# A change to a kernel

A Trainium2 kernel in raw Bass. Each change is traced through the code before it is run; then its result is given, and at the end why.

## The inputs

From the reference program:

~~~python
kernel_name = 'mk_conv_preact_d4_conv_nchw2048_r2_3e54d6'
~~~

The reference program's inputs, by name, type and shape:

~~~text
x: float32 [4, 1024, 32, 32]
L0_conv_cfc_w: float32 [1024, 3]
L0_conv_bn_w: float32 [1024]
L0_conv_bn_b: float32 [1024]
L1_conv_cfc_w: float32 [1024, 3]
L1_conv_bn_w: float32 [1024]
L1_conv_bn_b: float32 [1024]
L2_conv_cfc_w: float32 [1024, 3]
L2_conv_bn_w: float32 [1024]
L2_conv_bn_b: float32 [1024]
L3_conv_conv_w: float32 [1024, 1024, 1, 9]
L3_conv_conv_b: float32 [1024]
L3_conv_prelu_a: float32 []
~~~

## The kernel

This version passes the check below. Parts that the changes do not touch are left out, as marked.

~~~python
import concourse.bass as bass
from concourse import mybir
from contextlib import ExitStack
import itertools
def gated_norm_and_column_scan_kernel(nc, x_cols, w_t, gate_params, conv_bias, prelu_slope, out_cols):
    fp32 = mybir.dt.float32
    fp32r = mybir.dt.float32r
    bf16 = mybir.dt.bfloat16
    fp16 = mybir.dt.float16
    i32 = mybir.dt.int32
    ALU = mybir.AluOpType
    ACT = mybir.ActivationFunctionType
    AX = mybir.AxisListType
    P, CT, COLS, NH = x_cols.shape
    N = 4
    H = NH // N
    C = CT * P
    PIX = H * COLS
    LAYERS = gate_params.shape[1]
    GROUP = C // 32
    NSTAT = 3
    MEDIAN_RANK = C * NSTAT // 2 - 1
    GN_EPS = 1e-5
    FIRST_PULL, FIRST_SPAN = 0.703952253, 2.38924456
    THIRD = 0.375
    BN_DIV = 1.0 / (1.0 + 1e-5) ** 0.5
    HALF = C // 2
    STEPS = 2 * (COLS - 1)
    SEARCH_LO, SEARCH_WIDTH = -149 / 256, 2.0
    MARKS = 8
    SHARES = P // (N * MARKS)
    ROUNDS = 8
    STEP = [SEARCH_WIDTH / MARKS ** (k + 1) for k in range(ROUNDS)]
    MARKED = N * MARKS
    TERMS = MARKED + 2
    VALUES = NSTAT * CT
    EACH = VALUES // SHARES // 2 * P
    COUNT_LIMIT = 2 * MEDIAN_RANK + 0.5 - SHARES * EACH
    BIG = 1e30
    COPY_COL = COLS - 4
    WARM_UPS = 16
    ctx = ExitStack()
    with ctx:
        def sb(name, shape, dt=fp32):
            return ctx.enter_context(nc.sbuf_tensor(name, shape, dt))
        def pb(name, shape, dt=fp32):
            return ctx.enter_context(nc.psum_tensor(name, shape, dt))
        def sem(name):
            return ctx.enter_context(nc.semaphore(name))
        x_sb = sb("x_sb", [P, CT, COLS, NH])
        pairing = ExitStack()
        pairs = pairing.enter_context(nc.sbuf_tensor("pairs", [P, 4 * C + P], fp32))
        pairing.close()
        w_hi = sb("w_hi", [P, CT, C], fp32r)
        landing = ExitStack()
        w_raw = landing.enter_context(nc.sbuf_tensor("w_raw", [P, CT, C], fp32))
# ... lines 57 to 59 left out
        ident = sb("ident", [P, P])
        a_scale = sb("a_scale", [P, N, CT])
        a_shift = sb("a_shift", [P, N, CT])
        g_scale = sb("g_scale", [P, N, CT])
        g_shift = sb("g_shift", [P, N, CT])
        bias = sb("bias", [P, CT])
        neg_bias = sb("neg_bias", [P, CT])
        slope = sb("slope", [P, 1])
        neg_slope = sb("neg_slope", [P, 1])
        scratch = ExitStack()
        def tmp(name, shape, dt=fp32):
            return scratch.enter_context(nc.sbuf_tensor(name, shape, dt))
        bn_parts = tmp("bn_parts", [P, CT, N, 2, 6])
        half_max = tmp("half_max", [P, 2, N, CT])
        last_max = tmp("last_max", [P, N])
        mean_div = tmp("mean_div", [P, N, CT])
        mean_var = tmp("mean_var", [P, N, CT, 2])
        cent = tmp("cent", [P, 1 + NSTAT, N, CT])
        grown = tmp("grown", [P, 2, N, CT])
        unit = tmp("unit", [P, N, NSTAT, CT])
# ... lines 80 to 98 left out
        below = tmp("below", [P, ROUNDS], fp16)
# ... lines 100 to 116 left out
        act_buf = sb("act_buf", [P, HALF])
        both_scale = sb("both_scale", [P, N, CT])
        both_shift = sb("both_shift", [P, N, CT])
        spreading = ExitStack()
        ps_values = spreading.enter_context(nc.psum_tensor("ps_values", [P, 2 * 512], fp32))
        spreading.close()
        ps_prods = pb("ps_prods", [P, 2 * HALF])
        ps_prod = [ps_prods[:, c * HALF:(c + 1) * HALF] for c in range(2)]
        ps_turns = pb("ps_turns", [P, 2 * 512])
        ps_turn = [ps_turns[:, r * 512:(r + 1) * 512] for r in range(2)]
        ps_below = pb("ps_below", [P, 2 * 512])
        ps_group = pb("ps_group", [P, 512])
# ... lines 129 to 132 left out
        ps_second = pb("ps_second", [P, 512])
        ps_var = ps_second[:, 0:N * CT]
        ps_mid = ps_second[:, 64:64 + P]
        ps_med = ps_second[:, 256:256 + N]
        ps_lows = ps_second[:, 384:384 + N]
        ps_warm = ps_below[:, 0:512]
        x_loaded = [[sem(f"x_loaded{ct}_{b}") for b in range(2)] for ct in range(CT)]
        act_summed = sem("act_summed")
        act_shift_done = sem("act_shift_done")
        scale_ready = sem("scale_ready")
        pairs_added = sem("pairs_added")
        pairs_read = sem("pairs_read")
        means_summed = sem("means_summed")
        params_loaded = sem("params_loaded")
        folded = sem("folded")
        masks_started = sem("masks_started")
        masks_ready = sem("masks_ready")
        w_loaded = [sem(f"w_loaded{ct}") for ct in range(CT)]
        w_hi_done = sem("w_hi_done")
        w_lo_done = sem("w_lo_done")
        dve_link = sem("dve_link")
        means_asked = sem("means_asked")
# ... lines 155 to 157 left out
        consts_ready = sem("consts_ready")
# ... lines 159 to 178 left out
        product_done = sem("product_done")
        raw_copied = sem("raw_copied")
        transposed = sem("transposed")
        biased = sem("biased")
        negated = sem("negated")
        above_added = sem("above_added")
        column_added = sem("column_added")
        hi_written = sem("hi_written")
        state_ready = sem("state_ready")
        a_state_read = sem("a_state_read")
        norm_scaled = sem("norm_scaled")
        norm_ready = sem("norm_ready")
# ... lines 191 to 201 left out
        W_THIRDS = 3 * CT
        MASKS = 4
        CONSTS = 11 + 2 * (ROUNDS - 1)
        def w_third(tile, q):
            return tile[:, q // 3, q % 3 * C // 3:(q % 3 + 1) * C // 3]
        def over_rows(v, cts=CT):
            return v[:, :, :].rearrange("p n c -> p c n").unsqueeze(3).broadcast_to([P, cts, N, H])
        def column(w, ct0=0, cts=CT):
            return x_sb[:, ct0:ct0 + cts, bass.ds(w, 1), :].rearrange("p c w m -> p c (w m)")
        def by_image(col):
            return col.rearrange("p c (n h) -> p c n h", n=N)
        waste = [t[:, :].rearrange("p (w h) -> p w h", w=COLS) for t in (ps_prods, ps_turns)]
        def vector_images(ct):
            return N if ct == CT - 1 else 0
        SUMMED = range(1, CT - 1)
        ps_sums = [ps_below[:, r * 512:(r + 1) * 512] for r in range(2)]
        pair_sums = pairs[:, 0:4 * C].rearrange("p (r b w m) -> p r b w m", r=2, b=2, w=COLS // 4)
        ident_mean = pairs[:, 4 * C:4 * C + P]
        act_passes = 1 + sum((1 if ct in SUMMED else 2) * (N - vector_images(ct)) for ct in range(CT))
        def copies(k):
            pair = x_sb[:, k, COPY_COL:COPY_COL + 2, :].rearrange("p w m -> p (w m)")
            each = unit[:, :, k, :].rearrange("p n c -> p c n").unsqueeze(3).broadcast_to([P, CT, N, MARKS])
            return pair.rearrange("p (c n j) -> p c n j", n=N, j=MARKS), each
        def copied(t):
            return x_sb[:, t // 2, COPY_COL + t % 2, :]
# ... lines 227 to 231 left out
        stage_col = stage[:, :].rearrange("p (c m) -> p c m", c=CT)
        @block.sync
        def _(sp):
            for ct in range(CT):
                for b in range(2):
                    cols = slice(b * COLS // 2, (b + 1) * COLS // 2)
                    sp.dma_start(x_sb[:, ct, cols, :], x_cols[:, ct, cols, :]).then_inc(x_loaded[ct][b], 16)
            for ct in range(CT):
                sp.dma_start(w_raw[:, ct, :], w_t[:, ct, :]).then_inc(w_loaded[ct], 16)
            sp.wait_ge(spread_high, LAYERS)
            sp.dma_start(x_sb[:, :, COPY_COL:COLS, :], x_cols[:, :, COPY_COL:COLS, :]).then_inc(x_back, 16)
            sp.wait_ge(state_ready, 4)
            sp.dma_start(stage_col, x_cols[:, :, COLS - 1, :]).then_inc(x_again, 16)
            with sp.Fori(0, COLS - 2) as b:
                w = COLS - 1 - b
                sp.compute_val(w)
                sp.wait_ge(out_ready, b + 1)
                sp.dma_start(stage_col, x_cols[:, :, bass.ds(w - 1, 1), :].rearrange("p c w m -> p c (w m)"))\
                    .then_inc(x_again, 16)
                sp.dma_start(out_cols[bass.ds(w, 1)].rearrange("w p (c m) -> p c (w m)", c=CT), column(w))\
                    .then_inc(out_stored, 16)
            sp.wait_ge(out_ready, COLS - 1)
            sp.dma_start(out_cols[1].rearrange("p (c m) -> p c m", c=CT), column(1)).then_inc(out_stored, 16)
            for q in range(4):
                pair = slice(2 * q, 2 * q + 2)
                sp.wait_ge(column_added, (STEPS - 1) * 4 + q + 5)
                sp.dma_start(out_cols[0].rearrange("p (c m) -> p c m", c=CT)[:, pair, :], column(0, 2 * q, 2))\
                    .then_inc(out_stored, 16)
            sp.wait_ge(out_stored, (COLS + 3) * 16)
        @block.gpsimd
        def _(pool):
            pool.memset(ident[:, :], 0.0).then_inc(masks_started, 1)
            pool.memset(group_ones[:, :], 1.0 / GROUP).then_inc(masks_started, 1)
            pool.memset(ones_bf[:, :], 1.0).then_inc(masks_ready, 1)
            pool.memset(ones[:, :], 1.0).then_inc(masks_ready, 1)
            pool.wait_ge(masks_started, 2)
            pool.affine_select(out=ident[:, :], in_=ident[:, :], compare_op=ALU.not_equal, fill=1.0,
                               base=0, pattern=[[-1, P]], channel_multiplier=1).then_inc(masks_ready, 1)
            quads = P // GROUP
            by_group = group_ones[:, :].rearrange("p (q c) -> p q c", q=quads)
            pool.affine_select(out=by_group, in_=by_group, compare_op=ALU.is_ge, fill=0.0,
                               base=0, pattern=[[-GROUP, quads], [0, GROUP]], channel_multiplier=1)\
                .then_inc(masks_started, 1)
            pool.wait_ge(masks_started, 3)
            pool.affine_select(out=by_group, in_=by_group, compare_op=ALU.is_ge, fill=0.0,
                               base=GROUP - 1, pattern=[[GROUP, quads], [0, GROUP]], channel_multiplier=-1)\
                .then_inc(masks_ready, 1)
            pool.wait_ge(masks_ready, MASKS)
            pool.memset(eights[:, :], 1.0).then_inc(masks_started, 1)
# ... lines 281 to 320 left out
            for k in range(ROUNDS - 1):
                pool.tensor_scalar(moves[:, k, 0:MARKED].rearrange("p (n j) -> p n j", n=N),
                                   own[:, 0:N].unsqueeze(2).broadcast_to([P, N, MARKS]), STEP[k], 0.0,
                                   ALU.mult, ALU.add).then_inc(consts_ready, 1)
                pool.tensor_scalar(moves[:, k, MARKED + 1:TERMS], places[:, 0:1], STEP[k + 1] - STEP[k], 0.0,
                                   ALU.mult, ALU.add).then_inc(consts_ready, 1)
            firsts = ident[:, 0:MARKED].rearrange("p (n j) -> p n j", n=N)[:, :, 0]
            pool.tensor_scalar(ident_mean, ident[:, :], 1.0 / PIX, 0.0, ALU.mult, ALU.add).then_inc(scale_ready, 1)
            for ct in SUMMED:
                for b in range(2):
                    pool.wait_ge(x_loaded[ct][b], 16)
                    if ct - SUMMED[0] >= 2:
                        pool.wait_ge(pairs_read, 2 * (ct - SUMMED[0] - 2) + b + 1)
                    lower, upper = (slice(COLS // 4 * q, COLS // 4 * (q + 1)) for q in (2 * b, 2 * b + 1))
                    pool.tensor_tensor(pair_sums[:, ct % 2, b, :, :], x_sb[:, ct, lower, :], x_sb[:, ct, upper, :], ALU.add)\
                        .then_inc(pairs_added, 1)
            pool.wait_ge(params_loaded, 48)
            pool.tensor_scalar(neg_bias[:, :], bias[:, :], -1.0, 0.0, ALU.mult, ALU.add).then_inc(folded, 1)
            pool.tensor_scalar(neg_slope[:, :], slope[:, :], -1.0, 0.0, ALU.mult, ALU.add).then_inc(folded, 1)
            for layer in range(LAYERS):
                pool.tensor_scalar(params[:, layer, NSTAT, :], params[:, layer, NSTAT, :], BN_DIV, 0.0,
# ... lines 342 to 348 left out
            def split_low():
                for q in itertools.islice(w_thirds, 1):
                    pool.wait_ge(w_hi_done, q // 3 + 1)
                    pool.tensor_tensor(w_third(w_lo, q), w_third(w_raw, q), w_third(w_hi, q).bitcast(fp32), ALU.subtract)\
                        .then_inc(w_lo_done, 1)
# ... lines 354 to 365 left out
        def _(act):
# ... lines 367 to 372 left out
            def plane_sum(plane, func, out, **affine):
                nonlocal passes
                if passes >= 2:
                    act.wait_ge(act_summed, passes - 1)
                act.activation(waste[passes % 2][:, 0:plane.shape[1], :], plane, func,
                               accum_out=out, **affine).then_inc(act_summed, 1)
                passes += 1
            def plane_of(n, ct):
                return x_sb[:, ct, :, n * H:(n + 1) * H]
            for ct in range(CT - 1):
                for b in range(2):
                    act.wait_ge(x_loaded[ct][b], 16)
                mine = range(vector_images(ct), N)
                if ct in SUMMED:
                    act.wait_ge(means_summed, ct - SUMMED[0] + 1)
                else:
                    for n in mine:
                        plane_sum(plane_of(n, ct), ACT.Copy, mean_var[:, n, ct, 0:1], scale=1.0 / PIX)
                act.wait_ge(act_summed, passes)
                act.activation(mean_div[:, mine[0]:N, ct], mean_var[:, mine[0]:N, ct, 0], ACT.Copy,
                               scale=-PIX ** -0.5).then_inc(act_shift_done, 1)
                act.wait_ge(act_shift_done, ct + 1)
                for n in mine:
                    plane_sum(plane_of(n, ct), ACT.Square, mean_var[:, n, ct, 1:2], scale=PIX ** -0.5,
                              bias=mean_div[:, n, ct:ct + 1])
            w_tiles = iter(range(CT))
            def split_high(count):
                for ct in itertools.islice(w_tiles, count):
                    act.wait_ge(w_loaded[ct], 16)
                    act.activation(w_hi[:, ct, :], w_raw[:, ct, :], ACT.Copy).then_inc(w_hi_done, 1)
            def count_signs(layer, k):
                with nc.allow_low_precision(reason="whole numbers up to 384 are exact in float16"):
                    act.activation(act_signs, ps_halves[0], ACT.Sign, bias=moves[:, k, MARKED:MARKED + 1], scale=-1.0,
                                   accum_out=balance[:, k:k + 1]).then_inc(act_counted, 1)
            split_high(3)
            act.wait_ge(consts_ready, CONSTS)
            for layer in range(LAYERS):
                act.wait_ge(unit_ready, 2 * layer + 1)
                act.activation(*copies(1), ACT.Copy).then_inc(act_copied, 1)
                act.wait_ge(spread_low, layer + 1)
                if layer > 0:
# ... lines 414 to 424 left out
            def copy_raw(i, c, r, bank=None):
                half = slice(r * 256, r * 256 + 256)
                act.wait_ge(column_added, i * 4 + (2 * c + r + 3))
                act.activation(act_buf[:, half], ps_prod[c if bank is None else bank][:, half], ACT.Copy)                    .then_inc(raw_copied, 1)
            def biased_sides(i, c, r):
                act.wait_ge(transposed, i * 4 + (2 * c + r + 1))
                for j in range(2):
                    ct = 4 * c + 2 * r + j
                    last = act.activation(act_buf[:, (2 * r + j) * P:(2 * r + j + 1) * P],
                                          ps_turn[r][:, j * P:(j + 1) * P], ACT.Identity,
                                          bias=bias[:, ct:ct + 1])
                last.then_inc(biased, 1)
                for j in range(2):
                    ct = 4 * c + 2 * r + j
                    last = act.activation(ps_below[:, r * 512 + j * P:r * 512 + (j + 1) * P],
                                          ps_turn[r][:, j * P:(j + 1) * P], ACT.Relu,
                                          bias=neg_bias[:, ct:ct + 1], scale=-1.0)
                last.then_inc(negated, 1)
# ... lines 443 to 449 left out
            final = STEPS - 1
            act.wait_ge(product_done, final * 2 + 1)
            for r in range(2):
                copy_raw(final, 0, r)
            for r in range(2):
                biased_sides(final, 0, r)
            for r in range(2):
                act.wait_ge(product_done, final * 2 + 2 + r)
                copy_raw(final, 1, r, bank=1 - r)
                biased_sides(final, 1, r)
        @block.tensor
        def _(pe):
            pe.wait_ge(masks_ready, MASKS)
            pe.wait_ge(consts_ready, CONSTS)
            def keep_warm(count, bank):
                for _ in range(count):
                    pe.matmul(bank[:, :], ones_bf[:, :], ones_bf[:, :].unsqueeze(1).broadcast_to([P, 4, P]), start=True, stop=True)
            pe.wait_ge(x_loaded[0][1], 16)
            keep_warm(10, ps_group)
            pe.wait_ge(scale_ready, 1)
            for ct in SUMMED:
                if ct - SUMMED[0] >= 2:
                    pe.wait_ge(means_summed, ct - SUMMED[0] - 1)
                for b in range(2):
                    pe.wait_ge(pairs_added, 2 * (ct - SUMMED[0]) + b + 1)
                    for q in range(2):
                        last = pe.matmul(ps_sums[ct % 2], ident_mean, pair_sums[:, ct % 2, b, 4 * q:4 * q + 4, :],
                                         start=(b == 0 and q == 0), stop=(b == 1 and q == 1))
                    last.then_inc(pairs_read, 1)
            pe.wait_ge(act_summed, act_passes - 2)
            keep_warm(11, ps_warm)
            flat = "p n c -> p (n c)"
            for layer in range(LAYERS + 1):
                pe.wait_ge(means_asked, layer + 1)
                if layer == 0:
                    pe.matmul(ps_means, group_ones[:, :], cent[:, 1, :, :].rearrange(flat), start=True, stop=True)\
# ... lines 486 to 509 left out
                def over_lanes(counts, k):
                    return counts[:, k:k + 1].broadcast_to([P, P])
# ... lines 512 to 540 left out
            def unit_products(c, k, between=None, part=None, low=None):
                cols = slice(0, HALF) if part is None else slice(part * 256, part * 256 + 256)
                out = ps_prod[0 if part else c][:, cols]
                w_cols = slice(c * HALF + cols.start, c * HALF + cols.stop)
                pe.matmul(out, s_hi[:, k, :], w_hi[:, k, w_cols], start=(k == 0), stop=False)
                if between:
                    between()
                pe.matmul(out, s_hi[:, k, :], w_lo[:, k, w_cols], start=False, stop=False)
                if low:
                    low()
                return pe.matmul(out, s_lo[:, k, :], w_hi[:, k, w_cols],
                                 start=False, stop=(k == CT - 1))
            def turn(r, copies):
                pe.wait_ge(raw_copied, copies)
                for j in range(2):
                    q = 2 * r + j
                    last = pe.transpose(ps_turn[r][:, j * P:(j + 1) * P], act_buf[:, q * P:(q + 1) * P], ident[:, :])
                last.then_inc(transposed, 1)
            def scan_step(i):
                for k in range(4):
                    if k % 2 == 0:
                        pe.wait_ge(state_ready, i * 4 + (k // 2 + 1))
                    if k == 1:
                        unit_products(0, k, lambda: turn(0, i * 4 - 1))
                        turn(1, i * 4)
                    else:
                        unit_products(0, k)
                for k in range(2):
                    unit_products(1, k)
                for k in range(4, CT):
                    if k % 2 == 0:
                        pe.wait_ge(state_ready, i * 4 + (k // 2 + 1))
                    last = unit_products(0, k)
                last.then_inc(product_done, 1)
                unit_products(1, 2)
                unit_products(1, 3, lambda: turn(0, i * 4 + 1)).then_inc(a_state_read, 1)
                turn(1, i * 4 + 2)
                for k in range(4, CT):
                    last = unit_products(1, k)
                last.then_inc(product_done, 1)
            def first_step():
                pe.wait_ge(first_high, 1)
                unit_products(0, 0, low=lambda: pe.wait_ge(first_ready, 1))
                unit_products(1, 0)
                pe.wait_ge(state_ready, 1)
                unit_products(0, 1)
                unit_products(1, 1)
                pe.wait_ge(state_ready, 2)
                for k in range(2, 4):
                    unit_products(0, k)
                pe.wait_ge(state_ready, 3)
                for k in range(4, 6):
                    unit_products(0, k)
                pe.wait_ge(state_ready, 4)
                for k in range(6, CT):
                    last = unit_products(0, k)
                last.then_inc(product_done, 1)
                unit_products(1, 2)
                unit_products(1, 3, lambda: turn(0, 1)).then_inc(a_state_read, 1)
                turn(1, 2)
                for k in range(4, CT):
                    last = unit_products(1, k)
                last.then_inc(product_done, 1)
            def final_step(i):
# ... lines 605 to 623 left out
                for k in range(6, CT):
                    last = unit_products(1, k, part=0)
                last.then_inc(product_done, 1)
                for k in range(5):
                    unit_products(1, k, part=1)
                turn(0, i * 4 + 3)
                for k in range(5, CT):
                    last = unit_products(1, k, part=1)
                last.then_inc(product_done, 1)
                turn(1, i * 4 + 4)
            first_step()
            scan_step(1)
            with pe.Fori(2, STEPS - 2, 2) as i:
# ... lines 637 to 641 left out
        def _(dve):
            links = [0]
            def mark(ins):
                links[0] += 1
                ins.then_inc(dve_link, 1)
                return links[0]
            def after(count):
                dve.wait_ge(dve_link, count)
            def link(ins):
                after(mark(ins))
            def rsqrt_seed(out, a):
                return dve.tensor_scalar(out.bitcast(i32), a.bitcast(i32), -0.5, float(0x5F1FFFF9), ALU.mult, ALU.add)
            def rsqrt_steps(out, a, u, v):
                link(dve.scalar_tensor_tensor(v, u, -THIRD * FIRST_PULL, a, ALU.mult, ALU.mult))
                link(dve.scalar_tensor_tensor(out, v, THIRD * FIRST_PULL * FIRST_SPAN, out, ALU.add, ALU.mult))
                link(dve.tensor_tensor(u, out, out, ALU.mult))
                link(dve.scalar_tensor_tensor(v, u, -1.0 / THIRD ** 2, a, ALU.mult, ALU.mult))
                link(dve.scalar_tensor_tensor(u, v, 10.0 / 3.0, v, ALU.add, ALU.mult))
                link(dve.scalar_tensor_tensor(out, u, 5.0, out, ALU.add, ALU.mult))
            group_var, plane_var = var[:, 0, :, :], var[:, 1, :, :]
            group_rstd, plane_rstd = rstd[:, 0, :, :], rstd[:, 1, :, :]
            def plane_tops(ct, cols, out):
                return dve.tensor_reduce(out, x_sb[:, ct, cols, :].rearrange("p w (n h) -> p n w h", n=N), AX.XY, ALU.max)
            def plane_means(ct):
                first = vector_images(ct)
                dve.wait_ge(pairs_read, 2 * (ct - SUMMED[0]) + 2)
                dve.tensor_reduce(mean_var[:, first:N, ct, 0],
                                  ps_sums[ct % 2].rearrange("p (w n h) -> p n w h", w=4, n=N)[:, first:N, :, :],
                                  AX.XY, ALU.add).then_inc(means_summed, 1)
            for ct in range(CT):
                for b in range(2):
                    dve.wait_ge(x_loaded[ct][b], 16)
                    cols = slice(b * COLS // 2, (b + 1) * COLS // 2)
                    if b == 0 and ct == CT - 1:
                        plane_means(ct - 1)
                    for n in range(vector_images(ct)):
                        last = dve.bn_stats(bn_parts[:, ct, n, b, :], x_sb[:, ct, cols, n * H:(n + 1) * H])
                    if b == 1 and vector_images(ct):
                        link(last)
                        for n in range(vector_images(ct)):
                            dve.bn_aggr(mean_var[:, n, ct, :], bn_parts[:, ct, n, :, :].rearrange("p b s -> p (b s)"))
                    if b == 1 and ct == CT - 1:
                        cols = slice(COLS // 2, 7 * COLS // 8)
                    last = plane_tops(ct, cols, half_max[:, b, :, ct])
                    if b == 0 and 1 < ct < CT - 1:
                        plane_means(ct - 1)
            link(last)
            dve.wait_ge(act_summed, act_passes)
            dve.tensor_copy(cent[:, 1, :, :], mean_var[:, :, :, 0]).then_inc(means_asked, 1)
            halves = mark(dve.tensor_tensor(cent[:, 2, :, :], half_max[:, 0, :, :], half_max[:, 1, :, :], ALU.max))
            dve.tensor_scalar(plane_var, mean_var[:, :, :, 1], PIX / (PIX - 1.0), 1e-30, ALU.mult, ALU.max)
            rest = mark(plane_tops(CT - 1, slice(7 * COLS // 8, COLS), last_max[:, :]))
            after(halves)
            after(rest)
            link(dve.tensor_tensor(cent[:, 2, :, CT - 1], cent[:, 2, :, CT - 1], last_max[:, :], ALU.max))
            def layer_constants():
                dve.memset(a_scale[:, :, :], 1.0)
                dve.memset(a_shift[:, :, :], 0.0)
                dve.wait_ge(masks_ready, MASKS)
                dve.wait_ge(consts_ready, CONSTS)
                dve.wait_ge(params_loaded, 48)
                dve.wait_ge(folded, 2 * LAYERS + 2)
                added = mark(dve.tensor_tensor(fold[:, :], ident[0:2 * N, 0:N], ident[0:2 * N, N:2 * N], ALU.add))
                dve.tensor_copy(cube[:, :, NSTAT, :],
                                params[:, 0, NSTAT + 1, :].unsqueeze(1).broadcast_to([P, N, CT]))
                after(added)
                dve.tensor_scalar(fold[:, :], fold[:, :], -0.5, None, ALU.mult)
# ... lines 709 to 822 left out
            def norm_column(w, count):
                dve.tensor_tensor(by_image(column(w)), by_image(column(w)), over_rows(g_scale), ALU.mult)\
                    .then_inc(norm_scaled, 1)
                dve.wait_ge(norm_scaled, count + 1)
                dve.tensor_tensor(by_image(column(w)), by_image(column(w)), over_rows(g_shift), ALU.add)\
                    .then_inc(norm_ready, 1)
            def state_high(pair, ct0, nth):
                dve.wait_ge(column_added, nth)
                dve.tensor_scalar(s_hi[:, ct0:ct0 + 2, :], pair, 1.0, None, ALU.mult)\
                    .then_inc(hi_written, 1)
            def state_low(pair, ct0, nth):
                dve.wait_ge(hi_written, nth - 4)
                dve.tensor_tensor(s_lo[:, ct0:ct0 + 2, :], pair,
                                  s_hi[:, ct0:ct0 + 2, :].bitcast(fp32), ALU.subtract).then_inc(state_ready, 1)
            def scan_step(i, w, last=False):
                for c in range(2):
                    def add_above(r):
                        y = act_buf[:, r * 256:(r + 1) * 256].rearrange("p (c m) -> p c m", c=2)
                        col = column(w, 4 * c + 2 * r, 2)
                        dve.wait_ge(biased, i * 4 + (2 * c + r + 1))
                        dve.scalar_tensor_tensor(col, y, 0.0, col, ALU.max, ALU.add).then_inc(above_added, 1)
                    def add_below(r):
                        below = ps_below[:, r * 512:r * 512 + 256].rearrange("p (c m) -> p c m", c=2)
                        col = column(w, 4 * c + 2 * r, 2)
                        dve.wait_ge(above_added, i * 4 + (2 * c + r + 1))
                        dve.wait_ge(negated, i * 4 + (2 * c + r + 1))
                        dve.scalar_tensor_tensor(col, below, neg_slope[:, 0:1], col, ALU.mult, ALU.add)\
                            .then_inc(column_added, 1)
                    nth = i * 4 + (2 * c + 5)
                    add_above(0)
                    add_below(0)
                    add_above(1)
                    if not last:
                        if c == 0:
                            dve.wait_ge(a_state_read, i + 1)
                        state_high(column(w, 4 * c, 2), 4 * c, nth)
                        state_low(column(w, 4 * c, 2), 4 * c, nth)
                    add_below(1)
                    if not last:
                        state_high(column(w, 4 * c + 2, 2), 4 * c + 2, nth + 1)
                        state_low(column(w, 4 * c + 2, 2), 4 * c + 2, nth + 1)
            def gated_column(nth):
                dve.wait_ge(x_again, nth * 16)
                dve.tensor_tensor(by_image(stage_col), by_image(stage_col), over_rows(a_scale), ALU.mult)\
                    .then_inc(out_scaled, 1)
                dve.wait_ge(out_scaled, nth)
                dve.tensor_tensor(by_image(stage_col), by_image(stage_col), over_rows(a_shift), ALU.add)\
                    .then_inc(out_shifted, 1)
            def output_column(w, nth, pairs):
                dve.wait_ge(state_ready, pairs)
                dve.wait_ge(out_shifted, nth)
                dve.tensor_tensor(column(w), column(w), stage_col, ALU.add).then_inc(out_ready, 1)
# ... lines 875 to 892 left out
            for q in range(1, 4):
                first_state(2 * q, 2, column_added, q + 1).then_inc(state_ready, 1)
            dve.wait_ge(x_back, 16)
            norm_column(1, 0)
            dve.wait_ge(norm_ready, 1)
            scan_step(0, 1)
            norm_column(2, 1)
            dve.tensor_tensor(both_scale[:, :, :], g_scale[:, :, :], a_scale[:, :, :], ALU.add)
            link(dve.tensor_tensor(both_shift[:, :, :], g_shift[:, :, :], a_shift[:, :, :], ALU.add))
            dve.tensor_tensor(by_image(column(0)), by_image(column(0)), over_rows(both_scale), ALU.mult)\
                .then_inc(kept_scaled, 1)
            dve.wait_ge(kept_scaled, 1)
            dve.tensor_tensor(by_image(column(0)), by_image(column(0)), over_rows(both_shift), ALU.add)\
                .then_inc(first_gated, 1)
            with dve.Fori(1, COLS - 2) as i:
                dve.wait_ge(norm_ready, i + 1)
                scan_step(i, i + 1)
                norm_column(i + 2, i + 1)
            dve.wait_ge(norm_ready, COLS - 1)
            scan_step(COLS - 2, COLS - 1)
            gated_column(1)
# ... lines 914 to 922 left out
def kernel(x, L0_conv_cfc_w, L0_conv_bn_w, L0_conv_bn_b, L1_conv_cfc_w, L1_conv_bn_w, L1_conv_bn_b,
# ... lines 924 to 929 left out
    p, ct = 128, c // 128
# ... lines 931 to 938 left out
    bias = np.ascontiguousarray(by_tile(L3_conv_conv_b)[:, 0, :])
# ... lines 940 to 942 left out
    args = [nc.dram_tensor(name, a.shape, mybir.dt.from_np(a.dtype), kind="ExternalInput").ap()
            for name, a in arrays.items()]
    out = nc.dram_tensor("out_cols", (w, p, ct * n * h), mybir.dt.float32, kind="ExternalOutput").ap()
# ... lines 946 to 949 left out
~~~

## The check

Each version is built for the chip and then run in the instruction-level simulator with its race detector on. The run must end, and the outputs must be finite and agree with the reference within bounds. A version can fail by a data race, a semaphore race, a deadlock, NaN or inf, wrong values, a read of memory that it has not written, or a refusal by the build. The simulator fills memory that was never written with NaN and refuses most reads of bytes that still belong to an earlier tile.

## Change 1, to the kernel above

~~~diff
--- before.py
+++ after.py
@@ -69,11 +69,12 @@
         scratch = ExitStack()
         def tmp(name, shape, dt=fp32):
             return scratch.enter_context(nc.sbuf_tensor(name, shape, dt))
-        bn_parts = tmp("bn_parts", [P, CT, N, 2, 6])
+        pilot = tmp("pilot", [P, N, CT])
         half_max = tmp("half_max", [P, 2, N, CT])
         last_max = tmp("last_max", [P, N])
         mean_div = tmp("mean_div", [P, N, CT])
-        mean_var = tmp("mean_var", [P, N, CT, 2])
+        squares_mean = tmp("squares_mean", [P, N, CT])
+        apart = tmp("apart", [P, 2, N, CT])
         cent = tmp("cent", [P, 1 + NSTAT, N, CT])
         grown = tmp("grown", [P, 2, N, CT])
         unit = tmp("unit", [P, N, NSTAT, CT])
@@ -136,6 +137,8 @@
         ps_med = ps_second[:, 256:256 + N]
         ps_lows = ps_second[:, 384:384 + N]
         ps_warm = ps_below[:, 0:512]
+        ps_last_below = [ps_group[:, 0:P], ps_second[:, 0:P]]
+        ps_last_above = [t[:, 0:P] for t in ps_turn]
         x_loaded = [[sem(f"x_loaded{ct}_{b}") for b in range(2)] for ct in range(CT)]
         act_summed = sem("act_summed")
         act_shift_done = sem("act_shift_done")
@@ -143,6 +146,7 @@
         pairs_added = sem("pairs_added")
         pairs_read = sem("pairs_read")
         means_summed = sem("means_summed")
+        pilot_ready = sem("pilot_ready")
         params_loaded = sem("params_loaded")
         folded = sem("folded")
         masks_started = sem("masks_started")
@@ -182,6 +186,7 @@
         biased = sem("biased")
         negated = sem("negated")
         above_added = sem("above_added")
+        last_raised = sem("last_raised")
         column_added = sem("column_added")
         hi_written = sem("hi_written")
         state_ready = sem("state_ready")
@@ -211,13 +216,11 @@
         def by_image(col):
             return col.rearrange("p c (n h) -> p c n h", n=N)
         waste = [t[:, :].rearrange("p (w h) -> p w h", w=COLS) for t in (ps_prods, ps_turns)]
-        def vector_images(ct):
-            return N if ct == CT - 1 else 0
-        SUMMED = range(1, CT - 1)
-        ps_sums = [ps_below[:, r * 512:(r + 1) * 512] for r in range(2)]
+        PILOT_COL = COLS // 4
+        ps_sums = [ps_below[:, r * 512:r * 512 + NH] for r in range(2)]
         pair_sums = pairs[:, 0:4 * C].rearrange("p (r b w m) -> p r b w m", r=2, b=2, w=COLS // 4)
         ident_mean = pairs[:, 4 * C:4 * C + P]
-        act_passes = 1 + sum((1 if ct in SUMMED else 2) * (N - vector_images(ct)) for ct in range(CT))
+        act_passes = 1 + N * CT
         def copies(k):
             pair = x_sb[:, k, COPY_COL:COPY_COL + 2, :].rearrange("p w m -> p (w m)")
             each = unit[:, :, k, :].rearrange("p n c -> p c n").unsqueeze(3).broadcast_to([P, CT, N, MARKS])
@@ -267,6 +270,8 @@
             pool.wait_ge(masks_started, 2)
             pool.affine_select(out=ident[:, :], in_=ident[:, :], compare_op=ALU.not_equal, fill=1.0,
                                base=0, pattern=[[-1, P]], channel_multiplier=1).then_inc(masks_ready, 1)
+            pool.wait_ge(masks_ready, 3)
+            pool.tensor_scalar(ident_mean, ident[:, :], 1.0 / PIX, 0.0, ALU.mult, ALU.add).then_inc(scale_ready, 1)
             quads = P // GROUP
             by_group = group_ones[:, :].rearrange("p (q c) -> p q c", q=quads)
             pool.affine_select(out=by_group, in_=by_group, compare_op=ALU.is_ge, fill=0.0,
@@ -325,15 +330,20 @@
                 pool.tensor_scalar(moves[:, k, MARKED + 1:TERMS], places[:, 0:1], STEP[k + 1] - STEP[k], 0.0,
                                    ALU.mult, ALU.add).then_inc(consts_ready, 1)
             firsts = ident[:, 0:MARKED].rearrange("p (n j) -> p n j", n=N)[:, :, 0]
-            pool.tensor_scalar(ident_mean, ident[:, :], 1.0 / PIX, 0.0, ALU.mult, ALU.add).then_inc(scale_ready, 1)
-            for ct in SUMMED:
+            def pair_add(ct, b, w0, count):
+                lower, upper = (slice(COLS // 4 * q + w0, COLS // 4 * q + w0 + count) for q in (2 * b, 2 * b + 1))
+                pool.tensor_tensor(pair_sums[:, ct % 2, b, w0:w0 + count, :], x_sb[:, ct, lower, :], x_sb[:, ct, upper, :],
+                                   ALU.add).then_inc(pairs_added, 1)
+            for ct in range(1, CT):
                 for b in range(2):
                     pool.wait_ge(x_loaded[ct][b], 16)
-                    if ct - SUMMED[0] >= 2:
-                        pool.wait_ge(pairs_read, 2 * (ct - SUMMED[0] - 2) + b + 1)
-                    lower, upper = (slice(COLS // 4 * q, COLS // 4 * (q + 1)) for q in (2 * b, 2 * b + 1))
-                    pool.tensor_tensor(pair_sums[:, ct % 2, b, :, :], x_sb[:, ct, lower, :], x_sb[:, ct, upper, :], ALU.add)\
-                        .then_inc(pairs_added, 1)
+                    if ct >= 3:
+                        pool.wait_ge(pairs_read, 2 * (ct - 2) + b + 1)
+                    if ct == CT - 1 and b == 1:
+                        pair_add(ct, b, 0, COLS // 8)
+                        pair_add(ct, b, COLS // 8, COLS // 8)
+                    else:
+                        pair_add(ct, b, 0, COLS // 4)
             pool.wait_ge(params_loaded, 48)
             pool.tensor_scalar(neg_bias[:, :], bias[:, :], -1.0, 0.0, ALU.mult, ALU.add).then_inc(folded, 1)
             pool.tensor_scalar(neg_slope[:, :], slope[:, :], -1.0, 0.0, ALU.mult, ALU.add).then_inc(folded, 1)
@@ -379,21 +389,14 @@
                 passes += 1
             def plane_of(n, ct):
                 return x_sb[:, ct, :, n * H:(n + 1) * H]
-            for ct in range(CT - 1):
+            for ct in range(CT):
+                act.wait_ge(pilot_ready, ct + 1)
+                act.activation(mean_div[:, :, ct], pilot[:, :, ct], ACT.Copy, scale=-PIX ** -0.5 / H).then_inc(act_shift_done, 1)
+                act.wait_ge(act_shift_done, ct + 1)
                 for b in range(2):
                     act.wait_ge(x_loaded[ct][b], 16)
-                mine = range(vector_images(ct), N)
-                if ct in SUMMED:
-                    act.wait_ge(means_summed, ct - SUMMED[0] + 1)
-                else:
-                    for n in mine:
-                        plane_sum(plane_of(n, ct), ACT.Copy, mean_var[:, n, ct, 0:1], scale=1.0 / PIX)
-                act.wait_ge(act_summed, passes)
-                act.activation(mean_div[:, mine[0]:N, ct], mean_var[:, mine[0]:N, ct, 0], ACT.Copy,
-                               scale=-PIX ** -0.5).then_inc(act_shift_done, 1)
-                act.wait_ge(act_shift_done, ct + 1)
-                for n in mine:
-                    plane_sum(plane_of(n, ct), ACT.Square, mean_var[:, n, ct, 1:2], scale=PIX ** -0.5,
+                for n in range(N):
+                    plane_sum(plane_of(n, ct), ACT.Square, squares_mean[:, n, ct:ct + 1], scale=PIX ** -0.5,
                               bias=mean_div[:, n, ct:ct + 1])
             w_tiles = iter(range(CT))
             def split_high(count):
@@ -453,32 +456,45 @@
                 copy_raw(final, 0, r)
             for r in range(2):
                 biased_sides(final, 0, r)
-            for r in range(2):
-                act.wait_ge(product_done, final * 2 + 2 + r)
-                copy_raw(final, 1, r, bank=1 - r)
-                biased_sides(final, 1, r)
+            act.wait_ge(product_done, final * 2 + 2)
+            copy_raw(final, 1, 0, bank=1)
+            biased_sides(final, 1, 0)
+            act.wait_ge(product_done, final * 2 + 3)
+            act.wait_ge(column_added, final * 4 + 6)
+            for j in range(2):
+                part = slice((2 + j) * P, (3 + j) * P)
+                act.activation(act_buf[:, part], ps_prod[0][:, part], ACT.Copy).then_inc(raw_copied, 1)
+            for j in range(2):
+                act.wait_ge(transposed, final * 4 + 4 + j)
+                act.activation(ps_below[:, 512 + j * P:512 + (j + 1) * P], ps_last_below[j], ACT.Relu,
+                               bias=neg_bias[:, CT - 2 + j:CT - 1 + j], scale=-1.0).then_inc(negated, 1)
         @block.tensor
         def _(pe):
-            pe.wait_ge(masks_ready, MASKS)
-            pe.wait_ge(consts_ready, CONSTS)
             def keep_warm(count, bank):
                 for _ in range(count):
                     pe.matmul(bank[:, :], ones_bf[:, :], ones_bf[:, :].unsqueeze(1).broadcast_to([P, 4, P]), start=True, stop=True)
-            pe.wait_ge(x_loaded[0][1], 16)
-            keep_warm(10, ps_group)
             pe.wait_ge(scale_ready, 1)
-            for ct in SUMMED:
-                if ct - SUMMED[0] >= 2:
-                    pe.wait_ge(means_summed, ct - SUMMED[0] - 1)
+            for b in range(2):
+                pe.wait_ge(x_loaded[0][b], 16)
+                for w in range(b * COLS // 2, (b + 1) * COLS // 2):
+                    last = pe.matmul(ps_sums[0], ident_mean, x_sb[:, 0, w, :], start=(w == 0), stop=(w == COLS - 1))
+                last.then_inc(pairs_read, 1)
+            added = 0
+            for ct in range(1, CT):
+                if ct >= 2:
+                    pe.wait_ge(means_summed, ct - 1)
                 for b in range(2):
-                    pe.wait_ge(pairs_added, 2 * (ct - SUMMED[0]) + b + 1)
-                    for q in range(2):
-                        last = pe.matmul(ps_sums[ct % 2], ident_mean, pair_sums[:, ct % 2, b, 4 * q:4 * q + 4, :],
-                                         start=(b == 0 and q == 0), stop=(b == 1 and q == 1))
+                    parts = 2 if ct == CT - 1 and b == 1 else 1
+                    for part in range(parts):
+                        added += 1
+                        pe.wait_ge(pairs_added, added)
+                        for w in range(part * COLS // 8, COLS // 4 if part == parts - 1 else COLS // 8):
+                            last = pe.matmul(ps_sums[ct % 2], ident_mean, pair_sums[:, ct % 2, b, w, :],
+                                             start=(b == 0 and w == 0), stop=(b == 1 and w == COLS // 4 - 1))
                     last.then_inc(pairs_read, 1)
-            pe.wait_ge(act_summed, act_passes - 2)
-            keep_warm(11, ps_warm)
             flat = "p n c -> p (n c)"
+            pe.wait_ge(masks_ready, MASKS)
+            pe.wait_ge(consts_ready, CONSTS)
             for layer in range(LAYERS + 1):
                 pe.wait_ge(means_asked, layer + 1)
                 if layer == 0:
@@ -550,6 +566,12 @@
                     low()
                 return pe.matmul(out, s_lo[:, k, :], w_hi[:, k, w_cols],
                                  start=False, stop=(k == CT - 1))
+            def last_turns(copies):
+                for j in range(2):
+                    pe.wait_ge(raw_copied, copies + j)
+                    part = act_buf[:, (2 + j) * P:(3 + j) * P]
+                    pe.transpose(ps_last_below[j], part, ident[:, :])
+                    pe.transpose(ps_last_above[j], part, ident[:, :]).then_inc(transposed, 1)
             def turn(r, copies):
                 pe.wait_ge(raw_copied, copies)
                 for j in range(2):
@@ -630,7 +652,7 @@
                 for k in range(5, CT):
                     last = unit_products(1, k, part=1)
                 last.then_inc(product_done, 1)
-                turn(1, i * 4 + 4)
+                last_turns(i * 4 + 4)
             first_step()
             scan_step(1)
             with pe.Fori(2, STEPS - 2, 2) as i:
@@ -662,38 +684,34 @@
             group_rstd, plane_rstd = rstd[:, 0, :, :], rstd[:, 1, :, :]
             def plane_tops(ct, cols, out):
                 return dve.tensor_reduce(out, x_sb[:, ct, cols, :].rearrange("p w (n h) -> p n w h", n=N), AX.XY, ALU.max)
+            def plane_pilot(ct):
+                dve.tensor_reduce(pilot[:, :, ct], x_sb[:, ct, PILOT_COL, :].rearrange("p (n h) -> p n h", n=N), AX.X, ALU.add)\
+                    .then_inc(pilot_ready, 1)
             def plane_means(ct):
-                first = vector_images(ct)
-                dve.wait_ge(pairs_read, 2 * (ct - SUMMED[0]) + 2)
-                dve.tensor_reduce(mean_var[:, first:N, ct, 0],
-                                  ps_sums[ct % 2].rearrange("p (w n h) -> p n w h", w=4, n=N)[:, first:N, :, :],
-                                  AX.XY, ALU.add).then_inc(means_summed, 1)
+                dve.wait_ge(pairs_read, 2 * ct + 2)
+                return dve.tensor_reduce(cent[:, 1, :, ct], ps_sums[ct % 2].rearrange("p (n h) -> p n h", n=N), AX.X, ALU.add)
             for ct in range(CT):
-                for b in range(2):
-                    dve.wait_ge(x_loaded[ct][b], 16)
-                    cols = slice(b * COLS // 2, (b + 1) * COLS // 2)
-                    if b == 0 and ct == CT - 1:
-                        plane_means(ct - 1)
-                    for n in range(vector_images(ct)):
-                        last = dve.bn_stats(bn_parts[:, ct, n, b, :], x_sb[:, ct, cols, n * H:(n + 1) * H])
-                    if b == 1 and vector_images(ct):
-                        link(last)
-                        for n in range(vector_images(ct)):
-                            dve.bn_aggr(mean_var[:, n, ct, :], bn_parts[:, ct, n, :, :].rearrange("p b s -> p (b s)"))
-                    if b == 1 and ct == CT - 1:
-                        cols = slice(COLS // 2, 7 * COLS // 8)
-                    last = plane_tops(ct, cols, half_max[:, b, :, ct])
-                    if b == 0 and 1 < ct < CT - 1:
-                        plane_means(ct - 1)
+                dve.wait_ge(x_loaded[ct][0], 16)
+                plane_pilot(ct)
+                plane_tops(ct, slice(0, COLS // 2), half_max[:, 0, :, ct])
+                if ct > 0:
+                    plane_means(ct - 1).then_inc(means_summed, 1)
+                dve.wait_ge(x_loaded[ct][1], 16)
+                last = plane_tops(ct, slice(COLS // 2, 7 * COLS // 8 if ct == CT - 1 else COLS), half_max[:, 1, :, ct])
             link(last)
+            halves = mark(dve.tensor_tensor(cent[:, 2, :, :], half_max[:, 0, :, :], half_max[:, 1, :, :], ALU.max))
+            plane_means(CT - 1).then_inc(means_asked, 1)
+            rest = mark(plane_tops(CT - 1, slice(7 * COLS // 8, COLS), last_max[:, :]))
+            off, off_square = apart[:, 0, :, :], apart[:, 1, :, :]
+            dve.wait_ge(means_asked, 1)
             dve.wait_ge(act_summed, act_passes)
-            dve.tensor_copy(cent[:, 1, :, :], mean_var[:, :, :, 0]).then_inc(means_asked, 1)
-            halves = mark(dve.tensor_tensor(cent[:, 2, :, :], half_max[:, 0, :, :], half_max[:, 1, :, :], ALU.max))
-            dve.tensor_scalar(plane_var, mean_var[:, :, :, 1], PIX / (PIX - 1.0), 1e-30, ALU.mult, ALU.max)
-            rest = mark(plane_tops(CT - 1, slice(7 * COLS // 8, COLS), last_max[:, :]))
+            link(dve.scalar_tensor_tensor(off, mean_div[:, :, :], PIX ** 0.5, cent[:, 1, :, :], ALU.mult, ALU.add))
             after(halves)
             after(rest)
-            link(dve.tensor_tensor(cent[:, 2, :, CT - 1], cent[:, 2, :, CT - 1], last_max[:, :], ALU.max))
+            dve.tensor_tensor(cent[:, 2, :, CT - 1], cent[:, 2, :, CT - 1], last_max[:, :], ALU.max)
+            link(dve.tensor_tensor(off_square, off, off, ALU.mult))
+            link(dve.tensor_tensor(plane_var, squares_mean[:, :, :], off_square, ALU.subtract))
+            link(dve.tensor_scalar(plane_var, plane_var, PIX / (PIX - 1.0), 1e-30, ALU.mult, ALU.max))
             def layer_constants():
                 dve.memset(a_scale[:, :, :], 1.0)
                 dve.memset(a_shift[:, :, :], 0.0)
@@ -834,6 +852,19 @@
                 dve.wait_ge(hi_written, nth - 4)
                 dve.tensor_tensor(s_lo[:, ct0:ct0 + 2, :], pair,
                                   s_hi[:, ct0:ct0 + 2, :].bitcast(fp32), ALU.subtract).then_inc(state_ready, 1)
+            def last_pair(i, w):
+                col = column(w, CT - 2, 2)
+                above = stage_col[:, CT - 2:CT, :]
+                for j in range(2):
+                    dve.wait_ge(transposed, i * 4 + 4 + j)
+                    dve.tensor_scalar(above[:, j, :], ps_last_above[j], bias[:, CT - 2 + j:CT - 1 + j], 0.0, ALU.add, ALU.max)\
+                        .then_inc(last_raised, 1)
+                dve.wait_ge(last_raised, 2)
+                dve.tensor_tensor(col, col, above, ALU.add).then_inc(above_added, 1)
+                below = ps_below[:, 512:512 + 256].rearrange("p (c m) -> p c m", c=2)
+                dve.wait_ge(above_added, i * 4 + 4)
+                dve.wait_ge(negated, i * 4 + 5)
+                dve.scalar_tensor_tensor(col, below, neg_slope[:, 0:1], col, ALU.mult, ALU.add).then_inc(column_added, 1)
             def scan_step(i, w, last=False):
                 for c in range(2):
                     def add_above(r):
@@ -851,6 +882,9 @@
                     nth = i * 4 + (2 * c + 5)
                     add_above(0)
                     add_below(0)
+                    if last and c == 1:
+                        last_pair(i, w)
+                        break
                     add_above(1)
                     if not last:
                         if c == 0:
@@ -897,14 +931,20 @@
             dve.wait_ge(norm_ready, 1)
             scan_step(0, 1)
             norm_column(2, 1)
-            dve.tensor_tensor(both_scale[:, :, :], g_scale[:, :, :], a_scale[:, :, :], ALU.add)
-            link(dve.tensor_tensor(both_shift[:, :, :], g_shift[:, :, :], a_shift[:, :, :], ALU.add))
+            dve.wait_ge(norm_ready, 2)
+            scan_step(1, 2)
+            norm_column(3, 2)
+            link(dve.tensor_tensor(both_scale[:, :, :], g_scale[:, :, :], a_scale[:, :, :], ALU.add))
             dve.tensor_tensor(by_image(column(0)), by_image(column(0)), over_rows(both_scale), ALU.mult)\
                 .then_inc(kept_scaled, 1)
+            dve.wait_ge(norm_ready, 3)
+            scan_step(2, 3)
+            norm_column(4, 3)
+            link(dve.tensor_tensor(both_shift[:, :, :], g_shift[:, :, :], a_shift[:, :, :], ALU.add))
             dve.wait_ge(kept_scaled, 1)
             dve.tensor_tensor(by_image(column(0)), by_image(column(0)), over_rows(both_shift), ALU.add)\
                 .then_inc(first_gated, 1)
-            with dve.Fori(1, COLS - 2) as i:
+            with dve.Fori(3, COLS - 2) as i:
                 dve.wait_ge(norm_ready, i + 1)
                 scan_step(i, i + 1)
                 norm_column(i + 2, i + 1)
~~~

### Trace

1. The diff in order.
- SBUF: `bn_parts` and `mean_var` go; `pilot`, `squares_mean`, `apart` arrive.
- PSUM: `ps_last_below` is in `ps_group` and `ps_second`; `ps_last_above` is in the two `ps_turn` banks.
- Semaphores: `pilot_ready` and `last_raised`.
- `ps_sums` shrinks to NH columns, `SUMMED` goes, and `act_passes` becomes 1 + N*CT.
- Pool: `ident_mean` is formed earlier, and pair adds cover ct 1 to 7, the last in two parts.
- ACT: the shift comes from the pilot, no `means_summed` wait remains, and there are only Square passes. The final quarter is split in two.
- PE: warm-ups go, ct 0 is summed straight from `x_sb`, pair sums go column by column, and `last_turns` is added.
- DVE: pilots, means into `cent`, a variance correction, `last_pair`, and two more peeled scan steps.

2. Shapes. `waste` views 1024 floats as COLS by H, and HALF = 512 gives C = 1024, CT = 8. With N = 4 this gives COLS = 32, H = 32, NH = 128. `pair_sums` is 2*2*8*128 = 4096 floats, and `ident_mean` occupies floats 4096 to 4223. SBUF temporaries change from 384 + 64 floats to 32 + 32 + 64, so space shrinks.

3. Is `ident_mean` ready before PE uses it? Pool waits `masks_ready` 3: the `ones_bf` memset, the `ones` memset and the ident select. The fourth increment is issued later on Pool. Its input ident is then complete. PE waits `scale_ready` 1. `ones_bf` is no longer needed early, and the MASKS and CONSTS waits still precede the first `group_ones` matmul. This closes.

4. PE sums and slot reuse.
- ct 0: two halves bring `pairs_read` to 2, in bank 0.
- ct 1: bank 1, no earlier sum there, `pairs_read` reaches 4.
- ct 2: bank 0 after `means_summed` 1, which is the DVE read of ct 0.
- ct 7: bank 1 after `means_summed` 6, the read of ct 5.

Pool at ct 3, b 0 waits 2*1+0+1 = 3, the PE read of ct 1, b 0. At ct 7, b 1 it waits 12, the read of ct 5, b 1. `pairs_added` is 13 before that half and 15 after its two parts; PE waits 14 and 15 for w 0..3 and 4..7. Each group starts at its first matmul only, so the accumulation is sound and there is no cycle.

5. Statistics. The pilot sum times -PIX^-0.5/H gives minus the pilot mean over sqrt(PIX), so Square accumulates the mean of (x-p)^2. `off` = mean_div*sqrt(PIX) + mean = mean - p, and its square is subtracted. The values agree. DVE waits `means_asked` 1 and `act_summed` 33 before reading; ACT makes one opening pass and 32 Squares. `mean_div` is read by its Square only after `act_shift_done` ct+1.

6. Removed waits on ACT. The old loop had `act.wait_ge(means_summed, ct - SUMMED[0] + 1)`, reaching 6 at ct = 6. Those increments sat on DVE reductions that followed all PE reads of the pair sums. What else depended on it? After the loop comes `split_high(3)`:
`act.activation(w_hi[:, ct, :], w_raw[:, ct, :], ACT.Copy)`.
The allocation is `pairs` entered, `pairing.close()`, then `w_hi = sb("w_hi", [P, CT, C], fp32r)`. `w_hi` therefore takes the bytes `pairs` released: tile 0 is floats 0..1023, tile 1 is 1024..2047, tile 2 is 2048..3071. Slot 0 of `pair_sums` is floats 0..2047 and slot 1 is 2048..4095.

7. Does another wait order these? Before `w_hi` tile 0, ACT has passed `pilot_ready` 8, `act_shift_done` 8, `x_loaded[7][0..1]`, its own `act_summed` counts and `w_loaded[0]`.
- `pilot_ready` 8 comes from `plane_pilot(7)`. On DVE the last `plane_means` before it is `plane_means(5)`, issued in iteration ct = 6, waiting `pairs_read` 12. That covers PE through ct 5 only.
- `plane_means(6)`, waiting 14, is issued after `plane_pilot(7)`.
- `x_loaded` and `w_loaded` come from DMAs that SP issues with no wait on Pool or PE.
- The `consts_ready` wait stands after `split_high(3)`. Pool finishes those increments before the pair adds, so it would not cover them anyway.
- The omitted opening ACT lines precede this loop; a wait there for the last pair reads would be long before any pilot is used, and the diff adds none.

8. Follow it. ct 6 uses slot 0: Pool writes floats 0..2047 and PE reads them to bring `pairs_read` to 13 and 14. ACT's writes of tiles 0 and 1 cover exactly those bytes. ct 7 uses slot 1: Pool writes 2048..4095 and PE reads them up to 16. ACT's tile 2 covers 2048..3071, its b = 0 half. The ACT write is unordered with the Pool write and the PE read. ACT's Square passes may make it late in time, but elapsed time is no dependency. The Trainium skill's overview states that engines run in parallel and synchronize only through semaphores, and calls unsynced access to the same memory a real hazard. This suspicion stays open as a race.

9. Tail of the scan. `raw_copied` final*4+4 and +5 precede each pair of transposes, and `transposed` follows at +4 and +5. ACT overwrites the upper `act_buf` after `column_added` final*4+6, when c0 r1 has been consumed. `negated` ends at final*4+5 and `above_added` at +4, as `last_pair` waits. `column_added` ends at +8, as SP expects. `ps_turn[0]` is rewritten after ACT's c1 r0 reads, since the raw copy is queued behind them and ScalarE is strict FIFO. `last_pair` reuses two `stage` tiles; whether column 1's output has been formed by then lies in omitted lines.

10. Peeled DVE steps. Steps 0, 1, 2 use columns 1, 2, 3, with `norm_ready` 1, 2, 3; the loop starts at 3 with wait 4. `both_scale` and `both_shift` are each linked before use, and `kept_scaled` is waited for before the shift. Column 0 is not touched by those steps. Closed.

11. Weighing. The arithmetic, counts and tail hold on the printed lines. The lost `means_summed` wait leaves `w_hi` tiles 0 to 2 unordered with the last uses of the aliased `pairs` buffer. A data race is the forecast; wrong values would need ACT to overtake PE in practice and are less likely.

Verdict before the run: it fails with a data race (chance of passing: 12 in 100).

### Result

The version failed with a data race.

~~~text
RaceCondition: Single-core race (core 0)
WRITE(w_hi) without proper synchronization with prior op READ(pairs) which is PE instruction #113, but this WRITE is only synchronized with PE instructions through #112.
Prior Instruction I-754 :  PE Matmult wait:S[pairs_added]>=11 out=[dt.float32@ps_below_set:[[1024, 128], [1, 128]]] in=[dt.float32@pairs_set:[[4224, 128], [1, 128]], dt.float32@pairs_set+4096:[[4224, 128], [1, 128]]] start_tensor_calc=True stop_tensor_calc=False tile_size=(128, 128) tile_position=(0, 0) 
Current Instruction I-432 : ACT Activation wait:S[w_loaded0]>=16 out=[dt.float32r@w_hi_set:[[8192, 128], [1, 1024]]] in=[dt.float32@w_raw_set:[[8192, 128], [1, 1024]], 0, 1, 0] func=ActivationFunctionType.Copy  update:S[w_hi_done]++1
~~~

## Trying a fix

Steps 6 to 8 found it: READ(pairs) #113, I-754 behind `pairs_added` 11, opens ct 6; WRITE(w_hi), I-432, is synchronized only through #112, the end of ct 5. ACT must wait for `pairs_read` 16 before `split_high(3)`, which covers all later tiles.

~~~diff
--- before.py
+++ after.py
@@ -408,4 +408,5 @@
                     act.activation(act_signs, ps_halves[0], ACT.Sign, bias=moves[:, k, MARKED:MARKED + 1], scale=-1.0,
                                    accum_out=balance[:, k:k + 1]).then_inc(act_counted, 1)
+            act.wait_ge(pairs_read, 2 * CT)
             split_high(3)
             act.wait_ge(consts_ready, CONSTS)
~~~

`pairs_read` reaches exactly 16 at the last ct 7 matmul, after every Pool pair add and every PE read of `pairs`, `ident_mean` included. No cycle arises: from DVE PE needs only `means_summed` 6, which DVE reaches without `act_summed`, and Pool reaches `pairs_added` 15 without a wait on ACT. The remaining risk is a fault hidden behind this one, in the `stage` reuse of `last_pair` or in scratch tiles that moved when `bn_parts` went. The printed counts close, so passing is likely. Chance of passing: 85 in 100.

The patched version passed the check.

The run confirms that waiting for all sixteen halves closes the reported race and uncovers no other fault in the simulator; the patched version was not run on a chip. It cures the fault and keeps the change. One wait guards every tile, so tiles 0 and 1, whose bytes are free at `pairs_read` 14, and tile 2, whose bytes are free at 15, give up a permitted overlap with the ct 7 sums. The forecast's doubts about `stage` and moved scratch tiles rested on left-out lines.

## Why change 1 failed

The code's aliasing decides the case, with the rule from the Trainium skill's overview that step 8 cites. In the passing kernel, `act.wait_ge(means_summed, ct - SUMMED[0] + 1)` reached 6 at ct = 6, behind DVE's wait for what was then the last pair read. A chip is exposed too: weights could enter the means. No wait keeps that write behind PE's reads; the version was not run on a chip.

The trace in hindsight. The forecast was right, and by the real cause. Steps 6 to 8 decided it: the aliased bytes, the lost `means_summed` wait, and how far `pilot_ready` 8 reaches. Recounted: `pairs_read` 12 after ct 5, 14 after ct 6 and 16 after ct 7; `pairs_added` 13 before the last half's two parts and 15 after; `act_summed` 33.

Step 7 touched ACT's left-out opening lines, but rightly noted that the diff adds no wait there. Step 9 left the reuse of `stage` open on omitted lines; the patched version's pass settles that doubt for the simulator only. Tile 2 against slot 1, also named in step 8, is closed by the same wait for 16.

To carry over. When a change removes a wait for a result that an engine no longer needs, check whether that wait also ordered the engine's later accesses to bytes that other engines use, here its writes to `w_hi` over the closed `pairs`, and count how far the remaining waits reach.
